# Start-up rework: input loads redistributed between the SP and ScalarE queues, TensorE warm-up matmuls, an early Exp on ScalarE, and a later half_gate step

A Trainium2 kernel in raw Bass, reviewed for correctness before it was run.

## The reference

~~~python
import numpy as np
import jax
import jax.numpy as jnp
def _softmax(x, axis=-1):
    return jax.nn.softmax(x, axis=axis)
def _gelu(x):
    return jax.nn.gelu(x, approximate=True)
def _silu(x):
    return jax.nn.silu(x)
def _sigmoid(x):
    return jax.nn.sigmoid(x)
def _layernorm(x, axis=-1, eps=1e-05):
    m = jnp.mean(x, axis=axis, keepdims=True)
    v = jnp.var(x, axis=axis, keepdims=True)
    return (x - m) / jnp.sqrt(v + eps)
def _scatter_add(tgt, idx, src, axis=0):
    return tgt.at[idx].add(src)
def _segment_sum(src, seg, n):
    return jax.ops.segment_sum(src, seg, n)
kernel_name = 'mk_seq_preln_d1_jaxref_r8_70b0e6'
def setup_inputs(seed: int=0):
    np.random.seed(seed)
    _w = jnp.asarray
    def _L0_attn_setup():
        import jax, jax.numpy as jnp
        import numpy as np
        B, S, E = (2, 256, 256)
        H = 16
        D = E // H
        def _rope(x):
            s, d = (x.shape[1], x.shape[3])
            pos = jnp.arange(s, dtype=jnp.float32)[:, None]
            theta = jnp.repeat(-jnp.arange(0, d, 2, dtype=jnp.float32) / d, 2)
            theta = jnp.power(10000.0, theta)
            angles = pos * theta[None, :]
            cos = jnp.cos(angles)[None, :, None, :]
            sin = jnp.sin(angles)[None, :, None, :]
            x_shift = jnp.stack((-x[..., 1::2], x[..., ::2]), axis=-1).reshape(x.shape)
            return x * cos + x_shift * sin
        key = jax.random.key(seed)
        ks = jax.random.split(key, 9)
        sc = 1.0 / np.sqrt(E)
        return {'x': jax.random.normal(ks[0], (B, S, E), jnp.float32), 'Wq': jax.random.normal(ks[1], (E, E), jnp.float32) * sc, 'bq': jax.random.normal(ks[2], (E,), jnp.float32) * 0.01, 'Wk': jax.random.normal(ks[3], (E, E), jnp.float32) * sc, 'bk': jax.random.normal(ks[4], (E,), jnp.float32) * 0.01, 'Wv': jax.random.normal(ks[5], (E, E), jnp.float32) * sc, 'bv': jax.random.normal(ks[6], (E,), jnp.float32) * 0.01, 'Wo': jax.random.normal(ks[7], (E, E), jnp.float32) * sc, 'bo': jax.random.normal(ks[8], (E,), jnp.float32) * 0.01}
    _L0_attn_in = _L0_attn_setup()
    def _L0_ffn_setup():
        import jax, jax.numpy as jnp
        import numpy as np
        B, S, H, I = (1, 64, 256, 768)
        def _quantized_matmul(x, w, scale):
            wq = w.astype(jnp.float8_e4m3fn).astype(x.dtype)
            y = jnp.einsum('bsi,io->bso', x, wq)
            return y * scale
        key = jax.random.key(seed)
        ks = jax.random.split(key, 7)
        return {'x': jax.random.normal(ks[0], (B, S, H), dtype=jnp.float32), 'gate_w': jax.random.normal(ks[1], (H, I), dtype=jnp.float32) * 0.02, 'up_w': jax.random.normal(ks[2], (H, I), dtype=jnp.float32) * 0.02, 'down_w': jax.random.normal(ks[3], (I, H), dtype=jnp.float32) * 0.02, 'gate_scale': jax.random.uniform(ks[4], (I,), dtype=jnp.float32, minval=0.5, maxval=1.5), 'up_scale': jax.random.uniform(ks[5], (I,), dtype=jnp.float32, minval=0.5, maxval=1.5), 'down_scale': jax.random.uniform(ks[6], (H,), dtype=jnp.float32, minval=0.5, maxval=1.5)}
    _L0_ffn_in = _L0_ffn_setup()
    _d = {'L0_attn_x': _L0_attn_in['x'], 'L0_attn_Wq': _L0_attn_in['Wq'], 'L0_attn_bq': _L0_attn_in['bq'], 'L0_attn_Wk': _L0_attn_in['Wk'], 'L0_attn_bk': _L0_attn_in['bk'], 'L0_attn_Wv': _L0_attn_in['Wv'], 'L0_attn_bv': _L0_attn_in['bv'], 'L0_attn_Wo': _L0_attn_in['Wo'], 'L0_attn_bo': _L0_attn_in['bo'], 'L0_ffn_gate_w': _L0_ffn_in['gate_w'], 'L0_ffn_up_w': _L0_ffn_in['up_w'], 'L0_ffn_down_w': _L0_ffn_in['down_w'], 'L0_ffn_gate_scale': _L0_ffn_in['gate_scale'], 'L0_ffn_up_scale': _L0_ffn_in['up_scale'], 'L0_ffn_down_scale': _L0_ffn_in['down_scale']}
    _x0 = _d['L0_attn_x']
    _d['L0_attn_x'] = jax.random.normal(jax.random.fold_in(jax.random.key(seed), 1), (1, 1024, 256), dtype=_x0.dtype)
    del _x0
    return _d
def reference(L0_attn_x, L0_attn_Wq, L0_attn_bq, L0_attn_Wk, L0_attn_bk, L0_attn_Wv, L0_attn_bv, L0_attn_Wo, L0_attn_bo, L0_ffn_gate_w, L0_ffn_up_w, L0_ffn_down_w, L0_ffn_gate_scale, L0_ffn_up_scale, L0_ffn_down_scale):
    def _L0_attn_ref(x, Wq, bq, Wk, bk, Wv, bv, Wo, bo):
        import jax, jax.numpy as jnp
        import numpy as np
        B, S, E = (2, 256, 256)
        H = 16
        D = E // H
        def _rope(x):
            s, d = (x.shape[1], x.shape[3])
            pos = jnp.arange(s, dtype=jnp.float32)[:, None]
            theta = jnp.repeat(-jnp.arange(0, d, 2, dtype=jnp.float32) / d, 2)
            theta = jnp.power(10000.0, theta)
            angles = pos * theta[None, :]
            cos = jnp.cos(angles)[None, :, None, :]
            sin = jnp.sin(angles)[None, :, None, :]
            x_shift = jnp.stack((-x[..., 1::2], x[..., ::2]), axis=-1).reshape(x.shape)
            return x * cos + x_shift * sin
        b, s, e = x.shape
        xq = (jnp.einsum('bse,fe->bsf', x, Wq) + bq).reshape(b, s, H, D)
        xk = (jnp.einsum('bse,fe->bsf', x, Wk) + bk).reshape(b, s, H, D)
        xv = (jnp.einsum('bse,fe->bsf', x, Wv) + bv).reshape(b, s, H, D)
        xq = _rope(xq)
        xk = _rope(xk)
        scores = jnp.einsum('bqhd,bkhd->bhqk', xq, xk) / jnp.sqrt(jnp.float32(D))
        causal = jnp.triu(jnp.ones((s, s), bool), k=1)
        scores = jnp.where(causal[None, None], -jnp.inf, scores)
        attn = jax.nn.softmax(scores, axis=-1)
        out = jnp.einsum('bhqk,bkhd->bqhd', attn, xv).reshape(b, s, e)
        return jnp.einsum('bse,fe->bsf', out, Wo) + bo
    def _L0_ffn_ref(x, gate_w, up_w, down_w, gate_scale, up_scale, down_scale):
        import jax, jax.numpy as jnp
        import numpy as np
        B, S, H, I = (1, 64, 256, 768)
        def _quantized_matmul(x, w, scale):
            wq = w.astype(jnp.float8_e4m3fn).astype(x.dtype)
            y = jnp.einsum('bsi,io->bso', x, wq)
            return y * scale
        gate = jax.nn.silu(_quantized_matmul(x, gate_w, gate_scale))
        up = _quantized_matmul(x, up_w, up_scale)
        fuse = gate * up
        return _quantized_matmul(fuse, down_w, down_scale)
    x = L0_attn_x
    x = x + _L0_attn_ref(_layernorm(x, axis=-1), L0_attn_Wq, L0_attn_bq, L0_attn_Wk, L0_attn_bk, L0_attn_Wv, L0_attn_bv, L0_attn_Wo, L0_attn_bo)
    x = x + _L0_ffn_ref(_layernorm(x, axis=-1), L0_ffn_gate_w, L0_ffn_up_w, L0_ffn_down_w, L0_ffn_gate_scale, L0_ffn_up_scale, L0_ffn_down_scale)
    return x
_drawn_inputs = setup_inputs
def setup_inputs(seed=0):
    import zlib
    import numpy as np
    out = dict(_drawn_inputs(seed))
    spreads = {}
    factors = {'L0_attn_bq': 33.177,
     'L0_attn_bk': 31.291,
     'L0_attn_bv': 5.721,
     'L0_attn_bo': 5.959,
     'L0_ffn_gate_scale': 5.342,
     'L0_ffn_up_scale': 6.194,
     'L0_ffn_down_scale': 6.024}
    for name, (base, spread) in spreads.items():
        noise = np.random.default_rng([zlib.crc32(name.encode()), seed]).standard_normal(out[name].shape)
        drawn = base * np.exp(spread * noise) if base else spread * noise
        out[name] = jnp.asarray(drawn.astype(out[name].dtype))
    for name, factor in factors.items():
        out[name] = (out[name] * factor).astype(out[name].dtype)
    return out
~~~

## The kernel before

This version passed the check below.

Parts that the change does not touch are left out, as marked.

~~~python
import numpy as np
import concourse.bass as bass
from concourse import mybir
from concourse.alu_op_type import AluOpType as ALU
from contextlib import ExitStack
P = 128
PATIENCE = {}
FAVOUR = {}
STACKS_BY_DVE = [4 * t for t in range(8)]
COS_BY_DVE = []
SPREAD_BY_DVE = []
MAX_AHEAD = 3
ROUND_AT = 60000.0
SECOND_PASS = list(range(8))
class Plan:
    HOP, HOP_TO_PE = 200.0, 290.0
    HOP_SAME = 80.0
    def __init__(self, patience, favour):
        self.steps, self.last = {}, {}
        self.patience, self.favour = patience, favour
    def add(self, step, engine, ns, after=(), banks=0, keeps=False, frees=None, late=0.0):
        kind = step[0]
        after = [a for a in after if a is not None]
        if kind in self.last:
            after.append(self.last[kind])
        self.steps[step] = (engine, ns, after, banks, frees, late)
        self.last[kind] = step
    @staticmethod
    def choose(bank_free, banks, t):
        if banks == 2:
            pairs = [(max(t, bank_free[b][0], bank_free[b + 1][0]), b) for b in range(0, 8, 2)
                     if b in bank_free and b + 1 in bank_free]
            return [min(pairs)[1], min(pairs)[1] + 1] if pairs else None
        singles = [(max(t, bank_free[b][0]), b ^ 1 in bank_free, b) for b in bank_free]
        return [min(singles)[2]] if singles else None
    def solve(self):
        steps = self.steps
        behind, users = {}, {k: [] for k in steps}
# ... lines 39 to 57 left out
        while ready:
            starts = {}
            for k in ready:
                engine, ns, after, banks, frees, late = steps[k]
                t = free_at.get(engine, 0.0)
                for a in after:
                    hop = ((0.0 if a[0] == k[0] or engine == "tensor" else self.HOP_SAME) if steps[a][0] == engine
                           else self.HOP_TO_PE if engine == "tensor" else self.HOP)
                    t = max(t, end[a] + hop)
                if banks:
# ... lines 68 to 95 left out
def plan_steps(T, TC, NG, G, FK, C, units, pieces, exps, first_piece, first_exp, first_pv, weight_pieces):
    p = Plan(PATIENCE, FAVOUR)
    NC = T // TC
    def at(kind, n):
        return (kind, n) if n >= 0 else None
    def by_stack(n):
        return ("stack_dve" if n in STACKS_BY_DVE else "stack_act", n)
    all_stacks = [by_stack(n) for n in range(4 * T)]
    for t in range(T):
        p.add(("x_in", t), f"dma_x{t}", 2700.0 + 1500.0 * min(t, 4))
    for i in range(4):
        p.add(("w_in", i), f"dma_w{i}", 4300.0 + 1500.0 * i)
    for i in range(3):
        p.add(("turn_w", i), "tensor", 700.0, [("w_in", i)], banks=1)
        p.add(("w_copy", i), "scalar", 478.0, [("turn_w", i)], frees=("turn_w", i))
    p.add(("turn_w", 3), "tensor", 430.0, [("w_in", 3)], banks=1)
    p.add(("w_copy", 3), "scalar", 478.0, [("turn_w", 3), ("w_copy", 2)], frees=("turn_w", 3))
    for t in range(T):
        p.add(("stats", t), "vector", 335.0, [("x_in", t), at("mean", t - 2)])
        p.add(("mean", t), "vector", 80.0, [("stats", t), at("xn", t - 2)])
        p.add(("eps", t), "vector", 65.0, [("mean", t)])
        p.add(("power", t), "gpsimd", 464.0, [("eps", t)])
        p.add(("xn", t), "vector", 323.0, [("power", t), at("turn_xn", t - 2)])
        p.add(("bo", t), "gpsimd", 687.0, [("xn", t), at("bo", t - 1)])
        p.add(("turn_xn", t), "tensor", 220.0, [("xn", t)], banks=1)
        p.add(("xn_copy", t), "scalar", 264.0, [("turn_xn", t), at("v", t - 4)], frees=("turn_xn", t))
        p.add(("qk", t), "tensor", 1710.0, [("xn_copy", t), ("w_copy", 1)], banks=1)
        p.add(("bias", t), "vector", 600.0, [("qk", t), at("rope", t - 2)], frees=("qk", t))
        p.add(("v", t), "tensor", 860.0, [("qk", t), ("w_copy", 2)], banks=1)
        p.add(("bias_v", t), "vector", 335.0, [("v", t)], frees=("v", t))
        cos_dve = t in COS_BY_DVE
        if cos_dve:
            p.add(("rope_cos", t), "vector", 600.0, [("bias", t), at("rope_sum", t - 2)])
        p.add(("rope", t), "gpsimd", 1700.0 if cos_dve else 2830.0, [("bias", t), at("rope_sum", t - 2)])
        p.add(("rope_sum", t), "vector", 600.0, [("rope", t), ("rope_cos", t) if cos_dve else None, at("rest", t - 2)])
        spread = t in SPREAD_BY_DVE
        p.add(("p1", t), "scalar", 530.0 if spread else 1380.0, [("rope_sum", t), at("turn_stack", 4 * (t - 2) + 3)])
        p.add(("rest", t), "vector", 660.0, [("p1", t), at("p3", t - 2)])
        if spread:
            p.add(("spread", t), "vector", 400.0, [("p1", t)])
        p.add(("p2", t), "scalar", 960.0, [("rest", t)])
        p.add(("p3", t), "gpsimd", 1200.0, [("p2", t)])
        for b in range(4):
            n = 4 * t + b
            p.add(("turn_stack", n), "tensor", 450.0, [("p3", t), ("spread", t) if spread else None, at("turn_stack", n - 1)], banks=1)
            if n in STACKS_BY_DVE:
                p.add(("stack_dve", n), "vector", 600.0, [("turn_stack", n)], frees=("turn_stack", n))
            else:
                p.add(("stack_act", n), "scalar", 904.0, [("turn_stack", n)], frees=("turn_stack", n))
    N = len(weight_pieces)
# ... lines 146 to 153 left out
    for u, (c, g) in enumerate(units):
# ... lines 155 to 164 left out
        p.add(("shift_in", u), "sync", 200.0, [("shift_copy", u)], late=2300.0)
    for v, u in enumerate(SECOND_PASS):
        c, g = units[u]
        for m, (j, pair, q0) in enumerate(exps[v]):
            e, n = first_exp[v] + m, first_pv[v] + j
            p.add(("score", v, m), "tensor", 2 * (C - q0) / 2.4 + 6.0,
# ... lines 171 to 174 left out
            if pair == 1:
                if j >= TC * c:
                    p.add(("mask", v, j), "gpsimd", 600.0, [("exp", v, m)])
                p.add(("pv", v, j), "tensor", 940.0 * (C - q0) / C,
                      [("exp", v, m), ("mask", v, j) if j >= TC * c else None,
                       ("bias_v", TC * (c + 1) - 1), ("o_copy", v - 1) if v and j == 0 else None],
                      banks=1 if j == 0 else 0)
        p.add(("o_copy", v), "scalar", 478.0, [("pv", v, exps[v][-1][0]), at("turn_o", v - 2)], frees=("pv", v, 0))
        p.add(("turn_o", v), "tensor", 440.0, [("o_copy", v), ("turn_w", 3)], banks=1)
        p.add(("norm", v), "vector", 630.0, [("turn_o", v), at("norm", v - 1)], frees=("turn_o", v))
    for t in range(T):
# ... lines 186 to 188 left out
        p.add(("project", t), "tensor", 880.0, [("attn_copy", t), ("w_copy", 3)], banks=1)
        p.add(("resid", t), "vector", 335.0, [("project", t), ("bo", T - 1)], frees=("project", t))
        p.add(("stats2", t), "vector", 335.0, [("resid", t), at("mean2", t - 2)])
        p.add(("mean2", t), "vector", 80.0, [("stats2", t), at("xn2", t - 2)])
        p.add(("eps2", t), "vector", 65.0, [("mean2", t)])
        p.add(("power2", t), "gpsimd", 464.0, [("eps2", t)])
        p.add(("xn2", t), "vector", 323.0, [("power2", t), at("turn_xn2", t - 2)])
        p.add(("turn_xn2", t), "tensor", 220.0, [("xn2", t)], banks=1)
        free = [("up", FK * c - 1)] if c else []
        p.add(("xh", t), "scalar", 264.0, [("turn_xn2", t)] + free)
        p.add(("xl", t), "vector", 335.0, [("xh", t)], frees=("turn_xn2", t))
    for n in range(FK * NC):
# ... lines 201 to 206 left out
        p.add(("fh", n), "scalar", 520.0, [("fuse", n), at("down", n - 2)])
        p.add(("fl", n), "gpsimd", 1225.0, [("fh", n)])
        p.add(("down", n), "tensor", 900.0, [("fl", n), at("scaled", 2 * c - 1) if it == 0 else None],
              banks=2 if it == 0 else 0)
    for c in range(NC):
        for b in range(2):
            k = 2 * c + b
            p.add(("scaled", k), "vector", 600.0, [("down", FK * (c + 1) - 1), at("out", k - 2)],
                  frees=("down", FK * c) if b else None)
            p.add(("out", k), "gpsimd", 1225.0, [("scaled", k), at("store", k - 2)])
            p.add(("store", k), "sync", 100.0, [("out", k)], late=2300.0)
    return p.solve()
def chunk_done(units, c):
    return max(v for v, u in enumerate(SECOND_PASS) if units[u][0] == c) + 1
def flat(lists, first, n, kind):
    if n < 0:
        return None
# ... lines 224 to 227 left out
def build(nc, x, Wq, bq, Wk, bk, Wv, bv, Wo, bo, gate_w, up_w, down_w, gate_scale, up_scale,
          down_scale, cos_t, sin_t, causal, ident, out):
    fp32, bf16, fp32r, i32 = mybir.dt.float32, mybir.dt.bfloat16, mybir.dt.float32r, mybir.dt.int32
    ACT = mybir.ActivationFunctionType
    AX = mybir.AxisListType
    S, E = x.shape[1], x.shape[2]
    H, D = 16, 16
    F = gate_w.shape[1]
    T = S // P
    EK = E // P
    FK = F // P
    C = 512
    NC = S // C
    TC = C // P
    G = 4
    NG = H // G
    SCALE = 1.0 / float(np.sqrt(D))
    STACK = 6 * D
    ROWS = STACK + 2
    X_LOADS = [(0, 1), (1, 2), (2, 4), (4, T)]
# ... lines 248 to 267 left out
    WP = 384
# ... lines 269 to 274 left out
    ctx = ExitStack()
    with ctx:
        def sb(name, shape, dt=fp32, scope=ctx):
            return scope.enter_context(nc.sbuf_tensor(name, shape, dt))
        def sem(name):
            return ctx.enter_context(nc.semaphore(name))
        x_sb = sb("x_sb", [P, T, E])
        q_stack = sb("q_stack", [P, H, S], bf16)
        k_stack = sb("k_stack", [P, H, S], bf16)
        v_ones = sb("v_ones", [P, T, H, 32])
        probs = sb("probs", [P, 2, G, C])
        wo_t = sb("wo_t", [P, EK, E])
        w_gate = sb("w_gate", [P, EK, F], fp32r)
        w_up = sb("w_up", [P, EK, F], fp32r)
        w_down = sb("w_down", [P, FK, E], fp32r)
        causal_sb = sb("causal_sb", [P, C])
        ident_sb = sb("ident_sb", [P, P])
        ident_bf = sb("ident_bf", [P, P], bf16)
        ones_row = sb("ones_row", [2, S], bf16)
        bo_bc = sb("bo_bc", [P, E])
        down_bc = sb("down_bc", [P, E])
        gate_col = sb("gate_col", [P, FK])
        up_col = sb("up_col", [P, FK])
        half_gate = sb("half_gate", [P, FK])
        half_gu = sb("half_gu", [P, FK])
        w_raw = sb("w_raw", [P, 2, WP])
        w_exp = sb("w_exp", [P, 2, WP])
        w_chk = sb("w_chk", [P, WP])
        maxes = sb("maxes", [P, 2, 2, G * TC])
        max_all = sb("max_all", [P, 2, G * TC])
        neg_max = sb("neg_max", [P, 2, TC, 2, G], bf16)
        max_rows = sb("max_rows", [2 * G, 2, C], bf16)
        max_junk = sb("max_junk", [P, 4, C], bf16)
        stats = sb("stats", [P, 2, 6])
        mean_var = sb("mean_var", [P, 2, 2])
        var_eps = sb("var_eps", [P, 2, 1])
        rstd = sb("rstd", [P, 2, 1])
# ... lines 312 to 317 left out
        loaded = ExitStack()
        w_in = sb("w_in", [P, 4, EK, E], scope=loaded)
        loaded.close()
        attn_s = sb("attn_s", [P, T, E])
        o_sb = sb("o_sb", [P, 2, C])
        early = ExitStack()
        def sa(name, shape, dt=fp32):
            return sb(name, shape, dt, early)
        w_t = sa("w_t", [P, EK, 3 * E])
        bias_bc = sa("bias_bc", [P, 3 * E])
        cos_sb = sa("cos_sb", [P, T, D])
        sin_sb = sa("sin_sb", [P, T, D])
        xn = sa("xn", [P, 2, E])
        xn_t = sa("xn_t", [P, 4, EK, P])
# ... lines 332 to 340 left out
        xh = sb("xh", [P, EK, C], fp32r)
        xl = sb("xl", [P, EK, C], fp32r)
        tanh_sb = sb("tanh_sb", [P, 2, C])
        gated = sb("gated", [P, 2, C])
        fuse = sb("fuse", [P, 2, C])
        fh = sb("fh", [P, 2, C], fp32r)
        fl = sb("fl", [P, 2, C], fp32r)
        scaled = sb("scaled", [P, 2, 2, E])
        out_sb = sb("out_sb", [P, 2, 2, E])
        ps = ctx.enter_context(nc.psum_tensor("ps", [P, 8, C], fp32))
        x_in = [sem(f"x_in{n}") for n in range(len(X_LOADS))]
        qkv_w_in = [sem(f"qkv_w_in{i}") for i in range(3)]
        wo_in, bias_in, rope_in = sem("wo_in"), sem("bias_in"), sem("rope_in")
        ident_in, mask_in, scale_in, bo_in, ones_in = (sem("ident_in"), sem("mask_in"), sem("scale_in"),
                                                       sem("bo_in"), sem("ones_in"))
        raw_in = [sem(f"raw_in{i}") for i in range(2)]
        shift_in = [sem(f"shift_in{u}") for u in range(len(units))]
        stored = [sem(f"stored{k}") for k in range(2 * NC)]
        half_set, ones_set, v_pads_set, ident_ready = (sem("half_set"), sem("ones_set"), sem("v_pads_set"),
                                                       sem("ident_ready"))
        w_turned, w_copied = sem("w_turned"), sem("w_copied")
        stats_ready, mean_ready, stats2_ready, mean2_ready = (sem("stats_ready"), sem("mean_ready"),
                                                              sem("stats2_ready"), sem("mean2_ready"))
        var_ready, rstd_ready, xn_ready, bo_added = sem("var_ready"), sem("rstd_ready"), sem("xn_ready"), sem("bo_added")
        xn_turned, xn_copied, qk_done, v_done = sem("xn_turned"), sem("xn_copied"), sem("qk_done"), sem("v_done")
        qk_biased, v_biased = sem("qk_biased"), sem("v_biased")
        rope_mul, rope_done = sem("rope_mul"), sem("rope_done")
        p1_ready, rest_ready, p2_ready, p3_ready = (sem("p1_ready"), sem("rest_ready"),
                                                    sem("p2_ready"), sem("p3_ready"))
        p1_spread, rope_cos_done, stack_turned = sem("p1_spread"), sem("rope_cos_done"), sem("stack_turned")
        stack_dve, stack_act = sem("stack_dve"), sem("stack_act")
        exponent_ready, magic_ready, piece_cut = sem("exponent_ready"), sem("magic_ready"), sem("piece_cut")
        piece_checked, piece_rounded = sem("piece_checked"), sem("piece_rounded")
        max_scored, max_taken = sem("max_scored"), sem("max_taken")
        neg_ready, shift_turned, shift_copied = sem("neg_ready"), sem("shift_turned"), sem("shift_copied")
        scored, exp_done, masked = sem("scored"), sem("exp_done"), sem("masked")
        pv_done, o_copied, o_turned, normed = sem("pv_done"), sem("o_copied"), sem("o_turned"), sem("normed")
# ... lines 378 to 387 left out
        w_dst = [w_gate, w_up, w_down]
        piece_width = [min(WP, w_dst[m].shape[2] - c0) for m, _, c0 in weight_pieces]
        def heads(buf, n, side):
            return buf[:, n % 2, side * E:(side + 1) * E].rearrange("p (h d) -> p h d", d=D)
        def blocks(n, side, which):
            return parts[:, n % 2, side * H:(side + 1) * H, which[side], :]
        def spread(src, dst):
            return src if dst.shape[2] == 1 else src.to_broadcast(dst.shape)
        def one(buf, n, side):
            return heads(buf, n, side).unsqueeze(2)
        def stack_copy(n):
            t, b = divmod(n, 4)
            return ((q_stack, k_stack)[b // 2][0:STACK, 8 * (b % 2):8 * (b % 2) + 8, t * P:(t + 1) * P],
                    ps[0:STACK, banks_of["turn_stack", n][0], :].bitcast(bf16).rearrange("p (h s) -> p h s", h=8))
        def dve_stacks(tiles):
            return len([n for n in STACKS_BY_DVE if n < 4 * tiles])
        @block.sync
        def _(sp):
            for n, (t0, t1) in enumerate(X_LOADS):
                sp.dma_start(x_sb[:, t0:t1, :], x[0, t0 * P:t1 * P, :].rearrange("(t p) e -> p t e", p=P)
                             ).then_inc(x_in[n], 16)
                if n < 3:
                    sp.dma_start(w_in[:, n, :, :], (Wq, Wk, Wv)[n].rearrange("(b p) e -> p b e", p=P)
                                 ).then_inc(qkv_w_in[n], 16)
            sp.dma_start(w_in[:, 3, :, :], Wo.rearrange("(b p) e -> p b e", p=P)).then_inc(wo_in, 16)
            sp.dma_start(causal_sb[:, :], causal).then_inc(mask_in, 16)
            sp.wait_ge(ones_set, 1)
            sp.dma_start(k_stack[STACK:ROWS, :, :],
                         ones_row[:, :].unsqueeze(1).to_broadcast([2, H, S])).then_inc(ones_in, 16)
            for step in order["sync"]:
                kind, n = step
                if kind == "raw":
                    m, kt, c0 = weight_pieces[n]
                    if n >= 2:
                        sp.wait_ge(piece_rounded, n - 1)
                    sp.dma_start(w_raw[:, n % 2, 0:piece_width[n]],
                                 (gate_w, up_w, down_w)[m][kt * P:(kt + 1) * P, c0:c0 + piece_width[n]]
                                 ).then_inc(raw_in[n % 2], 16)
                elif kind == "shift_in":
                    c, g = units[n]
                    sp.wait_ge(shift_copied, n + 1)
                    for p in range(2):
                        sp.dma_start(q_stack[STACK + p:STACK + p + 1, g * G:(g + 1) * G, c * C:(c + 1) * C],
                                     max_rows[p * G:(p + 1) * G, n % 2, :]).then_inc(shift_in[n], 16)
                elif kind == "store":
                    t = 2 * n
                    sp.wait_ge(out_ready, n + 1)
                    sp.dma_start(out[0, t * P:(t + 2) * P, :].rearrange("(t p) e -> p t e", p=P),
                                 out_sb[:, n % 2, :, :]).then_inc(stored[n], 16)
            for s in stored:
                sp.wait_ge(s, 16)
        @block.gpsimd
        def _(pool):
            nc.gpsimd.memset(minus_half[:, :], -0.5).then_inc(half_set, 1)
            pool.wait_ge(half_set, 1)
            nc.gpsimd.memset(ones_row[:, :], 1.0).then_inc(ones_set, 1)
            pool.wait_ge(ones_set, 1)
            for step in order["gpsimd"]:
                kind, n = step[:2]
                if kind == "power":
                    pool.wait_ge(var_ready, n + 1)
                    nc.gpsimd.tensor_tensor(rstd[:, n % 2, :], var_eps[:, n % 2, :], minus_half[:, :],
                                            ALU.pow).then_inc(rstd_ready, 1)
                elif kind == "bo":
                    if n == 0:
                        pool.wait_ge(bo_in, 16)
                    pool.wait_ge(xn_ready, n + 1)
                    nc.gpsimd.tensor_tensor(x_sb[:, n, :], x_sb[:, n, :], bo_bc[:, :], ALU.add).then_inc(bo_added, 1)
                elif kind == "rope":
                    if n == 0:
                        pool.wait_ge(rope_in, 32)
                    pool.wait_ge(qk_biased, n + 1)
                    if n >= 2:
                        pool.wait_ge(rope_done, n - 1)
                    v = qk[:, n % 2, :].rearrange("p (h i two) -> p h i two", two=2, i=D // 2)
                    o = qk_sin[:, n % 2, :].rearrange("p (h i two) -> p h i two", two=2, i=D // 2)
                    s = sin_sb[:, n, :].rearrange("p (i two) -> p i two", two=2)
                    if n not in COS_BY_DVE:
                        nc.gpsimd.tensor_tensor(qk_cos[:, n % 2, :].rearrange("p (h d) -> p h d", d=D),
                                                qk[:, n % 2, :].rearrange("p (h d) -> p h d", d=D),
                                                cos_sb[:, n, :].unsqueeze(1).to_broadcast([P, 2 * H, D]), ALU.mult)
                    for a in range(2):
                        last = nc.gpsimd.tensor_tensor(o[:, :, :, a], v[:, :, :, 1 - a],
                                                       s[:, :, a].unsqueeze(1).to_broadcast([P, 2 * H, D // 2]), ALU.mult)
                    last.then_inc(rope_mul, 1)
                elif kind == "p3":
                    pool.wait_ge(p2_ready, n + 1)
                    for side in range(2):
                        last = nc.gpsimd.tensor_tensor(blocks(n, side, P3_BLOCKS), one(rest, n, side),
                                                       blocks(n, side, P2_FIRST), ALU.subtract)
                    last.then_inc(p3_ready, 1)
                elif kind == "round":
                    raw, e = w_raw[:, n % 2, 0:piece_width[n]], w_exp[:, n % 2, 0:piece_width[n]]
                    pool.wait_ge(magic_ready, n + 1)
                    nc.gpsimd.tensor_tensor(raw, raw, e, ALU.add).then_inc(piece_cut, 1)
                    pool.wait_ge(piece_cut, 2 * n + 1)
                    nc.gpsimd.tensor_tensor(raw, raw, e, ALU.subtract).then_inc(piece_cut, 1)
                elif kind == "rounded":
                    m, kt, c0 = weight_pieces[n]
                    w = piece_width[n]
                    pool.wait_ge(piece_checked, n + 1)
                    nc.gpsimd.tensor_tensor(w_dst[m][:, kt, c0:c0 + w], w_raw[:, n % 2, 0:w], w_chk[:, 0:w],
                                            ALU.add).then_inc(piece_rounded, 1)
                elif kind == "mask":
# ... lines 492 to 496 left out
                    block_ = probs[:, k % 2, :, i * P:(i + 1) * P]
                    nc.gpsimd.affine_select(out=block_, in_=block_, compare_op=ALU.is_ge, fill=0.0, base=0,
                                            pattern=[[0, G], [1, P]], channel_multiplier=-1).then_inc(masked, 1)
                elif kind == "power2":
                    pool.wait_ge(var2_ready, n + 1)
                    nc.gpsimd.tensor_tensor(rstd2[:, n % 2, :], var_eps2[:, n % 2, :], minus_half[:, :],
                                            ALU.pow).then_inc(rstd2_ready, 1)
                elif kind == "fl":
                    pool.wait_ge(fh_ready, n + 1)
                    nc.gpsimd.tensor_tensor(fl[:, n % 2, :], fuse[:, n % 2, :], fh[:, n % 2, :].bitcast(fp32),
                                            ALU.subtract).then_inc(fl_ready, 1)
                elif kind == "out":
                    pool.wait_ge(scaled_done, n + 1)
                    if n >= 2:
                        pool.wait_ge(stored[n - 2], 16)
                    nc.gpsimd.tensor_tensor(out_sb[:, n % 2, :, :], scaled[:, n % 2, :, :],
                                            x_sb[:, 2 * n:2 * n + 2, :], ALU.add).then_inc(out_ready, 1)
        @block.scalar
        def _(act):
            act.dma_start(ident_sb[:, :], ident).then_inc(ident_in, 16)
            for i, b in enumerate((bq, bk, bv)):
                act.dma_start(bias_bc[:, i * E:(i + 1) * E],
                              b.rearrange("(a n) -> a n", a=1).to_broadcast([P, E])).then_inc(bias_in, 16)
            act.dma_start(cos_sb[:, :, :], cos_t.rearrange("(t p) d -> p t d", p=P)).then_inc(rope_in, 16)
            act.dma_start(sin_sb[:, :, :], sin_t.rearrange("(t p) d -> p t d", p=P)).then_inc(rope_in, 16)
            act.dma_start(bo_bc[:, :], bo.rearrange("(a n) -> a n", a=1).to_broadcast([P, E])).then_inc(bo_in, 16)
            act.dma_start(down_bc[:, :], down_scale.rearrange("(a n) -> a n", a=1).to_broadcast([P, E])).then_inc(scale_in, 16)
            act.dma_start(gate_col[:, :], gate_scale.rearrange("(a p) -> p a", p=P),
                          allow_slow_non_contiguous=True).then_inc(scale_in, 16)
            act.dma_start(up_col[:, :], up_scale.rearrange("(a p) -> p a", p=P),
                          allow_slow_non_contiguous=True).then_inc(scale_in, 16)
            act.wait_ge(ident_in, 16)
            nc.scalar.copy(ident_bf[:, :], ident_sb[:, :]).then_inc(ident_ready, 1)
            for step in order["scalar"]:
                kind, n = step[:2]
                if kind == "w_copy":
                    act.wait_ge(w_turned, n + 1)
                    dst = w_t[:, :, n * E:(n + 1) * E] if n < 3 else wo_t[:, :, :]
                    nc.scalar.copy(dst, ps[:, banks_of["turn_w", n][0], :].rearrange("p (k f) -> p k f", k=EK)
                                   ).then_inc(w_copied, 1)
                elif kind == "xn_copy":
                    act.wait_ge(xn_turned, n + 1)
                    if n >= 4:
                        act.wait_ge(v_done, n - 3)
                    nc.scalar.copy(xn_t[:, n % 4, :, :],
                                   ps[:, banks_of["turn_xn", n][0], 0:EK * P].rearrange("p (k s) -> p k s", k=EK)
                                   ).then_inc(xn_copied, 1)
                elif kind == "p1":
                    act.wait_ge(rope_done, n + 1)
                    if n >= 2:
                        act.wait_ge(stack_turned, 4 * (n - 1))
                    for side in range(2):
                        dst = blocks(n, side, P1_FIRST if n in SPREAD_BY_DVE else P1_BLOCKS)
                        last = nc.scalar.copy(dst, spread(one(qk_rot, n, side), dst))
                    last.then_inc(p1_ready, 1)
# ... lines 552 to 609 left out
        def _(dve):
            n_steps = [0]
            def then_wait(ins):
                n_steps[0] += 1
                ins.then_inc(dve_step, 1)
# ... lines 615 to 617 left out
            for step in order["vector"]:
                kind, n = step[:2]
                if kind == "stats":
                    dve.wait_ge(x_in[[t1 > n for _, t1 in X_LOADS].index(True)], 16)
                    if n >= 2:
                        dve.wait_ge(mean_ready, n - 1)
# ... lines 624 to 632 left out
                elif kind == "xn":
# ... lines 634 to 636 left out
                    nc.vector.tensor_scalar(xn[:, n % 2, :], x_sb[:, n, :], mean_var[:, n % 2, 0:1], rstd[:, n % 2, :],
                                            ALU.subtract, ALU.mult).then_inc(xn_ready, 1)
                elif kind == "bias":
                    if n == 0:
                        dve.wait_ge(bias_in, 48)
                    dve.wait_ge(qk_done, n + 1)
                    if n >= 2:
                        dve.wait_ge(rope_mul, n - 1)
                    nc.vector.tensor_tensor(qk[:, n % 2, :], ps[:, banks_of["qk", n][0], :], bias_bc[:, 0:2 * E],
                                            ALU.add).then_inc(qk_biased, 1)
                elif kind == "bias_v":
                    dve.wait_ge(v_done, n + 1)
                    nc.vector.tensor_tensor(v_ones[:, n, :, 0:D],
                                            ps[:, banks_of["v", n][0], 0:E].rearrange("p (h d) -> p h d", d=D),
                                            bias_bc[:, 2 * E:3 * E].rearrange("p (h d) -> p h d", d=D), ALU.add).then_inc(v_biased, 1)
                elif kind == "rope_cos":
                    dve.wait_ge(qk_biased, n + 1)
# ... lines 654 to 703 left out
                elif kind == "taken":
# ... lines 705 to 716 left out
                    if diagonal:
                        nc.vector.tensor_tensor_reduce(
                            out=max_junk[:, k % 4, 0:w], in0=ps[:, bank, 0:w], in1=causal_sb[:, C - w:C],
                            scale=1.0, scalar=-3.0e38, op0=ALU.add, op1=ALU.max,
                            accum_out=maxes[:, u % 2, k0 // C, col:col + 1]).then_inc(max_taken, 1)
                    else:
                        nc.vector.reduce_max(maxes[:, u % 2, k0 // C, col:col + 1], ps[:, bank, 0:w],
                                             AX.X).then_inc(max_taken, 1)
# ... lines 725 to 737 left out
                elif kind == "norm":
# ... lines 739 to 742 left out
                    nc.vector.tensor_tensor(attn_s[:, TC * c:TC * (c + 1), g * G * D:(g + 1) * G * D]
                                            .rearrange("p t (h d) -> p t h d", d=D), o[:, :, :, 0:D],
                                            inv_sum[:, n % 2, :, :].unsqueeze(3).to_broadcast([P, TC, G, D]),
                                            ALU.mult).then_inc(normed, 1)
                elif kind == "resid":
# ... lines 748 to 782 left out
                elif kind == "fuse":
                    it = n % FK
                    if n == 0:
                        then_wait(nc.vector.tensor_tensor(half_gu[:, :], half_gate[:, :], up_col[:, :], ALU.mult))
                    dve.wait_ge(up_done, n + 1)
                    dve.wait_ge(gated_done, n + 1)
                    if n >= 2:
                        dve.wait_ge(fl_ready, n - 1)
                    nc.vector.scalar_tensor_tensor(fuse[:, n % 2, :], gated[:, n % 2, :], half_gu[:, it:it + 1],
                                                   ps[:, banks_of["up", n][0], :], ALU.mult, ALU.mult).then_inc(fuse_done, 1)
                elif kind == "scaled":
                    c, b = divmod(n, 2)
                    dve.wait_ge(down_done, FK * (c + 1))
                    if n >= 2:
                        dve.wait_ge(out_ready, n - 1)
                    nc.vector.tensor_tensor(scaled[:, b, :, :],
                                            ps[:, banks_of["down", FK * c][b], :].rearrange("p (t e) -> p t e", t=2),
                                            down_bc[:, :].unsqueeze(1).to_broadcast([P, 2, E]), ALU.mult).then_inc(scaled_done, 1)
                if step == ("bias", 0):
                    dve.wait_ge(scale_in, 48)
                    then_wait(nc.vector.tensor_scalar(half_gate[:, :], gate_col[:, :], 0.5, None, ALU.mult))
        @block.tensor
        def _(pe):
            empties = {"w_copy": w_copied, "xn_copy": xn_copied, "bias": qk_biased,
                       "bias_v": v_biased, "shift_copy": shift_copied, "o_copy": o_copied, "norm": normed,
                       "attn_copy": attn_copied, "resid": resid_done, "xl": xl_ready, "gated": gated_done,
                       "fuse": fuse_done,
                       "scaled": scaled_done}
            def emptied(step):
                if step[0] == "taken":
                    return max_taken, first_piece[step[1]] + step[2] + 1
                if step[0] == "exp":
                    return exp_done, first_exp[step[1]] + step[2] + 1
                if step[0] == "stack_dve":
                    return stack_dve, len([n for n in STACKS_BY_DVE if n <= step[1]])
                if step[0] == "stack_act":
                    return stack_act, step[1] + 1 - len([n for n in STACKS_BY_DVE if n <= step[1]])
                return empties[step[0]], step[1] + 1
            for step in order["tensor"]:
                kind, n = step[:2]
                bank = banks_of.get(step, [None])
                for last_user in former.get(step, []):
                    if last_user:
                        pe.wait_ge(*emptied(last_user))
                if kind == "turn_w":
                    if n == 0:
                        pe.wait_ge(ident_in, 16)
                    pe.wait_ge(qkv_w_in[n] if n < 3 else wo_in, 16)
                    for k in range(EK):
                        for b in range(EK):
                            o = (k * EK + b) * P
                            last = nc.tensor.transpose(ps[:, bank[0], o:o + P], w_in[:, n, b, k * P:(k + 1) * P], ident_sb[:, :])
                    last.then_inc(w_turned, 1)
                elif kind == "turn_xn":
                    if n == 0:
                        pe.wait_ge(ident_in, 16)
                    pe.wait_ge(xn_ready, n + 1)
# ... lines 840 to 870 left out
                elif kind == "max":
# ... lines 872 to 879 left out
                    nc.tensor.matmul(ps[:, bank[0], 0:w], q_stack[0:STACK, g * G + h, t * P:(t + 1) * P],
                                     k_stack[0:STACK, g * G + h, k0:k0 + w], start=True, stop=True).then_inc(max_scored, 1)
                elif kind == "shift":
                    pe.wait_ge(neg_ready, n + 1)
# ... lines 884 to 887 left out
                elif kind == "score":
# ... lines 889 to 895 left out
                    for i in range(2):
                        h = g * G + 2 * pair + i
                        last = nc.tensor.matmul(ps[:, bank[i], q0:C], k_stack[0:ROWS, h, j * P:(j + 1) * P],
                                                q_stack[0:ROWS, h, c * C + q0:(c + 1) * C], start=True, stop=True)
                    last.then_inc(scored, 1)
                elif kind == "pv":
# ... lines 902 to 969 left out
_INS = ['L0_attn_x', 'L0_attn_Wq', 'L0_attn_bq', 'L0_attn_Wk', 'L0_attn_bk', 'L0_attn_Wv', 'L0_attn_bv',
        'L0_attn_Wo', 'L0_attn_bo', 'L0_ffn_gate_w', 'L0_ffn_up_w', 'L0_ffn_down_w', 'L0_ffn_gate_scale',
        'L0_ffn_up_scale', 'L0_ffn_down_scale']
def _constants():
    S, D, C = 1024, 16, 512
# ... lines 975 to 982 left out
def kernel(**inputs):
# ... lines 984 to 987 left out
    for name, a in [(n, inputs[n]) for n in _INS] + list(_constants().items()):
        a = np.ascontiguousarray(a)
        arrays[f"in_{name}_dram"] = a
        args.append(nc.dram_tensor(f"in_{name}_dram", a.shape, mybir.dt.from_np(a.dtype), kind="ExternalInput").ap())
    out = nc.dram_tensor("out_0_dram", (1, 1024, 256), mybir.dt.float32, kind="ExternalOutput").ap()
# ... lines 993 to 996 left out
~~~

## The change

The change shortens the start of the kernel. Most small loads leave the ScalarE queue, so that ScalarE issues only the identity and Wk loads, and SP loads x, the weights, biases and tables in the order in which they are needed. A zeroed `warm` tile feeds eight throwaway matmuls that bring TensorE's clock up while the first loads are in flight, and a one-element Exp brings the activation table in early. The `half_gate` product moves to after the last QK bias, so that VectorE does not wait for the late scale loads at tile 0.

~~~diff
--- before.py
+++ after.py
@@ -8,8 +8,9 @@
 FAVOUR = {}
 STACKS_BY_DVE = [4 * t for t in range(8)]
 COS_BY_DVE = []
 SPREAD_BY_DVE = []
+WARM_UP = 8
 MAX_AHEAD = 3
 ROUND_AT = 60000.0
 SECOND_PASS = list(range(8))
 class Plan:
@@ -289,8 +290,9 @@
         w_down = sb("w_down", [P, FK, E], fp32r)
         causal_sb = sb("causal_sb", [P, C])
         ident_sb = sb("ident_sb", [P, P])
         ident_bf = sb("ident_bf", [P, P], bf16)
+        warm = sb("warm", [P, C], bf16)
         ones_row = sb("ones_row", [2, S], bf16)
         bo_bc = sb("bo_bc", [P, E])
         down_bc = sb("down_bc", [P, E])
         gate_col = sb("gate_col", [P, FK])
@@ -355,8 +357,9 @@
                                                        sem("bo_in"), sem("ones_in"))
         raw_in = [sem(f"raw_in{i}") for i in range(2)]
         shift_in = [sem(f"shift_in{u}") for u in range(len(units))]
         stored = [sem(f"stored{k}") for k in range(2 * NC)]
+        warm_set = sem("warm_set")
         half_set, ones_set, v_pads_set, ident_ready = (sem("half_set"), sem("ones_set"), sem("v_pads_set"),
                                                        sem("ident_ready"))
         w_turned, w_copied = sem("w_turned"), sem("w_copied")
         stats_ready, mean_ready, stats2_ready, mean2_ready = (sem("stats_ready"), sem("mean_ready"),
@@ -402,16 +405,37 @@
         def dve_stacks(tiles):
             return len([n for n in STACKS_BY_DVE if n < 4 * tiles])
         @block.sync
         def _(sp):
-            for n, (t0, t1) in enumerate(X_LOADS):
+            def load_x(n):
+                t0, t1 = X_LOADS[n]
                 sp.dma_start(x_sb[:, t0:t1, :], x[0, t0 * P:t1 * P, :].rearrange("(t p) e -> p t e", p=P)
                              ).then_inc(x_in[n], 16)
-                if n < 3:
-                    sp.dma_start(w_in[:, n, :, :], (Wq, Wk, Wv)[n].rearrange("(b p) e -> p b e", p=P)
-                                 ).then_inc(qkv_w_in[n], 16)
-            sp.dma_start(w_in[:, 3, :, :], Wo.rearrange("(b p) e -> p b e", p=P)).then_inc(wo_in, 16)
+            def load_w(n):
+                sp.dma_start(w_in[:, n, :, :], (Wq, Wk, Wv, Wo)[n].rearrange("(b p) e -> p b e", p=P)
+                             ).then_inc(qkv_w_in[n] if n < 3 else wo_in, 16)
+            def load_bias(n):
+                sp.dma_start(bias_bc[:, n * E:(n + 1) * E],
+                             (bq, bk, bv)[n].rearrange("(a n) -> a n", a=1).to_broadcast([P, E])).then_inc(bias_in, 16)
+            load_x(0)
+            load_w(0)
+            load_x(1)
+            load_bias(0)
+            load_bias(1)
+            load_w(2)
+            load_bias(2)
+            sp.dma_start(cos_sb[:, :, :], cos_t.rearrange("(t p) d -> p t d", p=P)).then_inc(rope_in, 16)
+            sp.dma_start(sin_sb[:, :, :], sin_t.rearrange("(t p) d -> p t d", p=P)).then_inc(rope_in, 16)
+            load_x(2)
+            load_x(3)
+            sp.dma_start(bo_bc[:, :], bo.rearrange("(a n) -> a n", a=1).to_broadcast([P, E])).then_inc(bo_in, 16)
+            load_w(3)
             sp.dma_start(causal_sb[:, :], causal).then_inc(mask_in, 16)
+            sp.dma_start(down_bc[:, :], down_scale.rearrange("(a n) -> a n", a=1).to_broadcast([P, E])).then_inc(scale_in, 16)
+            sp.dma_start(gate_col[:, :], gate_scale.rearrange("(a p) -> p a", p=P),
+                         allow_slow_non_contiguous=True).then_inc(scale_in, 16)
+            sp.dma_start(up_col[:, :], up_scale.rearrange("(a p) -> p a", p=P),
+                         allow_slow_non_contiguous=True).then_inc(scale_in, 16)
             sp.wait_ge(ones_set, 1)
             sp.dma_start(k_stack[STACK:ROWS, :, :],
                          ones_row[:, :].unsqueeze(1).to_broadcast([2, H, S])).then_inc(ones_in, 16)
             for step in order["sync"]:
@@ -437,8 +461,9 @@
             for s in stored:
                 sp.wait_ge(s, 16)
         @block.gpsimd
         def _(pool):
+            nc.gpsimd.memset(warm[:, :], 0.0).then_inc(warm_set, 1)
             nc.gpsimd.memset(minus_half[:, :], -0.5).then_inc(half_set, 1)
             pool.wait_ge(half_set, 1)
             nc.gpsimd.memset(ones_row[:, :], 1.0).then_inc(ones_set, 1)
             pool.wait_ge(ones_set, 1)
@@ -513,19 +538,11 @@
                                             x_sb[:, 2 * n:2 * n + 2, :], ALU.add).then_inc(out_ready, 1)
         @block.scalar
         def _(act):
             act.dma_start(ident_sb[:, :], ident).then_inc(ident_in, 16)
-            for i, b in enumerate((bq, bk, bv)):
-                act.dma_start(bias_bc[:, i * E:(i + 1) * E],
-                              b.rearrange("(a n) -> a n", a=1).to_broadcast([P, E])).then_inc(bias_in, 16)
-            act.dma_start(cos_sb[:, :, :], cos_t.rearrange("(t p) d -> p t d", p=P)).then_inc(rope_in, 16)
-            act.dma_start(sin_sb[:, :, :], sin_t.rearrange("(t p) d -> p t d", p=P)).then_inc(rope_in, 16)
-            act.dma_start(bo_bc[:, :], bo.rearrange("(a n) -> a n", a=1).to_broadcast([P, E])).then_inc(bo_in, 16)
-            act.dma_start(down_bc[:, :], down_scale.rearrange("(a n) -> a n", a=1).to_broadcast([P, E])).then_inc(scale_in, 16)
-            act.dma_start(gate_col[:, :], gate_scale.rearrange("(a p) -> p a", p=P),
-                          allow_slow_non_contiguous=True).then_inc(scale_in, 16)
-            act.dma_start(up_col[:, :], up_scale.rearrange("(a p) -> p a", p=P),
-                          allow_slow_non_contiguous=True).then_inc(scale_in, 16)
+            act.dma_start(w_in[:, 1, :, :], Wk.rearrange("(b p) e -> p b e", p=P)).then_inc(qkv_w_in[1], 16)
+            act.wait_ge(warm_set, 1)
+            nc.scalar.activation(warm[0:1, 0:1], warm[0:1, 1:2], ACT.Exp)
             act.wait_ge(ident_in, 16)
             nc.scalar.copy(ident_bf[:, :], ident_sb[:, :]).then_inc(ident_ready, 1)
             for step in order["scalar"]:
                 kind, n = step[:2]
@@ -797,9 +814,9 @@
                         dve.wait_ge(out_ready, n - 1)
                     nc.vector.tensor_tensor(scaled[:, b, :, :],
                                             ps[:, banks_of["down", FK * c][b], :].rearrange("p (t e) -> p t e", t=2),
                                             down_bc[:, :].unsqueeze(1).to_broadcast([P, 2, E]), ALU.mult).then_inc(scaled_done, 1)
-                if step == ("bias", 0):
+                if step == ("bias", T - 1):
                     dve.wait_ge(scale_in, 48)
                     then_wait(nc.vector.tensor_scalar(half_gate[:, :], gate_col[:, :], 0.5, None, ALU.mult))
         @block.tensor
         def _(pe):
@@ -817,8 +834,11 @@
                     return stack_dve, len([n for n in STACKS_BY_DVE if n <= step[1]])
                 if step[0] == "stack_act":
                     return stack_act, step[1] + 1 - len([n for n in STACKS_BY_DVE if n <= step[1]])
                 return empties[step[0]], step[1] + 1
+            pe.wait_ge(warm_set, 1)
+            for _ in range(WARM_UP):
+                nc.tensor.matmul(ps[:, 7, :], warm[:, 0:P], warm[:, :], start=True, stop=True)
             for step in order["tensor"]:
                 kind, n = step[:2]
                 bank = banks_of.get(step, [None])
                 for last_user in former.get(step, []):
~~~

## The check

The check is the build for the chip, then a run in the instruction-level simulator with its race detector on. The run must end, and the outputs must be finite and agree with the reference within bounds. The ways it can end:

A. it passes
B. a data race: two accesses to the same memory (SBUF, PSUM or DRAM) that nothing orders, a PSUM bank conflict among them
C. a semaphore race: a wait that different increments can meet, or an increment or clear that is not ordered with a wait and can change what the wait sees
D. deadlock or hang: instructions wait on each other for ever, whether the build finds the cycle, the simulator stops, or the run times out
E. NaN or inf turns up in an output or on the way
F. wrong values: finite, but they differ from the reference by more than the check allows
G. a read of memory that was never written or still holds another tile's data, or an access out of bounds
H. the build refuses the kernel: no space, an operand or instruction that the hardware rules do not allow, or a check of the builder such as low-precision accumulation
I. the chip stops the program with an error

## The review, before the run

**`warm` (least trusted).** GpSimd writes the whole tile once, with `nc.gpsimd.memset(warm[:, :], 0.0).then_inc(warm_set, 1)`. Two engines then pass the same gate, `wait_ge(warm_set, 1)`.

- TensorE runs `nc.tensor.matmul(ps[:, 7, :], warm[:, 0:P], warm[:, :], ...)` eight times. Each matmul reads every partition and all 512 columns, and columns 0 to 127 also serve as weights.
- ScalarE runs `nc.scalar.activation(warm[0:1, 0:1], warm[0:1, 1:2], ACT.Exp)`. It reads column 1 and writes column 0 of partition 0 in the same tile.

The memset is ordered before both. Nothing orders the two against each other. The activation carries no `then_inc`, the matmuls carry none, and neither engine waits for the other at that point. ScalarE's earlier instructions are only two DMA issues, and TensorE has none.

Element `warm[0, 0]` is therefore written by ScalarE while all eight matmuls may read it, both as stationary and as moving operand. The Trainium skill's "Trainium Architecture — The Big Picture" says engines run in parallel and synchronise only through semaphores.

The overlap is also real in time. Eight 512-column matmuls on a cold array take about 8 × 427 ns = 3.4 µs, by the cold gap in "TensorE: Matmul & The Clock Gate". The Exp starts at the same semaphore value, and even a table load of a microsecond or two lands its write inside that span.

The value is harmless: exp(0) = 1 replaces a 0, and the product in bank 7 is discarded. The detector judges accesses, not use, so this is a read and a write of the same bytes without order.

**PSUM bank 7.** The warm-up writes come first in TensorE's program. Any planned user of bank 7 is first written by TensorE, later in the same queue, with `start=True` or a transpose. A reader waits on that later instruction, and TensorE completes matmuls in order. Safe.

**DMA semaphores.**
- `bias_in` gets 3 × 16 = 48 and is waited at 48.
- `rope_in` gets 32 and is waited at 32.
- `scale_in` gets 48 and is waited at 48.
- `bo_in`, `wo_in`, `mask_in`, each `x_in[n]` and each `qkv_w_in[n]` get one 16. Wk now comes from ScalarE on `qkv_w_in[1]`, and SP skips `load_w(1)`.

Every wait on these three shared semaphores, `bias_in`, `rope_in` and `scale_in`, asks for its full total, so no partial mix can satisfy it.

**Missing or doubled loads.** X pieces 0 to 3, Wq, Wv and Wo, three biases, cos, sin, bo, causal and three scale tensors are on SP; ident and Wk are on ScalarE. Each is loaded once.

**Deadlock.** SP issues all these loads before its first wait, `sp.wait_ge(ones_set, 1)`. GpSimd's first three memsets depend on no other engine. The plan and so the engine orders are unchanged. Safe.

**`half_gate`.** It is now written after `("bias", T - 1)`, with a wait for 48 and `then_wait`. `fuse` step 0 reads it on VectorE. The hidden tanh step presumably reads it on ScalarE, reached through `xl` and the gate matmuls. `resid` depends on `("bo", T - 1)`, which needs the last `xn`, and the whole chunk-0 attention precedes the FFN. The last bias should come well before. Small residual risk.

**`w_in` over `attn_s`.** Wo arrives later, but `turn_w` 3 waits for `wo_in`, and `turn_o` follows `turn_w` 3 in the plan before `norm` writes `attn_s`. Safe.

**Space.** `warm` adds 1 KiB per partition. A rough sum of the visible tiles and the likely hidden ones comes close to the usable size, so a refusal is possible but not likely.

**Shapes and dtypes.** bf16 [128,128] by [128,512] into a full fp32 bank is legal. Zero input gives finite output everywhere.

Chances: A 5%, B 88%, C 1%, D 1%, E 0.5%, F 0.5%, G 1%, H 2.5%, I 0.5%.

Forecast: B

## The result

The version failed with a data race.

~~~text
RaceCondition: Single-core race (core 0)
WRITE(warm) without proper synchronization with prior op READ(warm) which is PE instruction #8, but this WRITE is only synchronized with PE instructions through #0.
Prior Instruction I-2099 :  PE Matmult out=[dt.float32@ps_set+3584:[[4096, 128], [1, 512]]] in=[dt.bfloat16@warm_set:[[512, 128], [1, 512]], dt.bfloat16@warm_set:[[512, 128], [1, 128]]] start_tensor_calc=True stop_tensor_calc=True tile_size=(128, 128) tile_position=(0, 0) 
Current Instruction I-439 : ACT Activation wait:S[warm_set]>=1 out=[dt.bfloat16@warm_set:[[512, 1], [1, 1]]] in=[dt.bfloat16@warm_set+1:[[512, 1], [1, 1]], 0, 1, 0] func=ActivationFunctionType.Exp 
~~~

## The repair

A later version passed the same check. Against the failing version:

~~~diff
--- before.py
+++ after.py
@@ -286,18 +286,19 @@
         probs = sb("probs", [P, 2, G, C])
         wo_t = sb("wo_t", [P, EK, E])
         w_gate = sb("w_gate", [P, EK, F], fp32r)
         w_up = sb("w_up", [P, EK, F], fp32r)
         w_down = sb("w_down", [P, FK, E], fp32r)
         causal_sb = sb("causal_sb", [P, C])
         ident_sb = sb("ident_sb", [P, P])
         ident_bf = sb("ident_bf", [P, P], bf16)
         warm = sb("warm", [P, C], bf16)
+        exp_of_zero = sb("exp_of_zero", [1, 1])
         ones_row = sb("ones_row", [2, S], bf16)
         bo_bc = sb("bo_bc", [P, E])
         down_bc = sb("down_bc", [P, E])
         gate_col = sb("gate_col", [P, FK])
         up_col = sb("up_col", [P, FK])
         half_gate = sb("half_gate", [P, FK])
         half_gu = sb("half_gu", [P, FK])
         w_raw = sb("w_raw", [P, 2, WP])
         w_exp = sb("w_exp", [P, 2, WP])
@@ -535,19 +536,19 @@
                     if n >= 2:
                         pool.wait_ge(stored[n - 2], 16)
                     nc.gpsimd.tensor_tensor(out_sb[:, n % 2, :, :], scaled[:, n % 2, :, :],
                                             x_sb[:, 2 * n:2 * n + 2, :], ALU.add).then_inc(out_ready, 1)
         @block.scalar
         def _(act):
             act.dma_start(ident_sb[:, :], ident).then_inc(ident_in, 16)
             act.dma_start(w_in[:, 1, :, :], Wk.rearrange("(b p) e -> p b e", p=P)).then_inc(qkv_w_in[1], 16)
             act.wait_ge(warm_set, 1)
-            nc.scalar.activation(warm[0:1, 0:1], warm[0:1, 1:2], ACT.Exp)
+            nc.scalar.activation(exp_of_zero[:, :], warm[0:1, 0:1], ACT.Exp)
             act.wait_ge(ident_in, 16)
             nc.scalar.copy(ident_bf[:, :], ident_sb[:, :]).then_inc(ident_ready, 1)
             for step in order["scalar"]:
                 kind, n = step[:2]
                 if kind == "w_copy":
                     act.wait_ge(w_turned, n + 1)
                     dst = w_t[:, :, n * E:(n + 1) * E] if n < 3 else wo_t[:, :, :]
                     nc.scalar.copy(dst, ps[:, banks_of["turn_w", n][0], :].rearrange("p (k f) -> p k f", k=EK)
                                    ).then_inc(w_copied, 1)
~~~

## Which parts matter

Each of these was run through the same check:

- only the part of the repair at lines 295 to 295 (from `ones_row = sb("ones_row", [2, S], bf16)`) of the failing version: failed with a data race, as before

## Why

**The fault.** The change makes one tile, `warm`, serve two engines. GpSimd fills it with `nc.gpsimd.memset(warm[:, :], 0.0).then_inc(warm_set, 1)`. TensorE waits with `pe.wait_ge(warm_set, 1)` and then issues `nc.tensor.matmul(ps[:, 7, :], warm[:, 0:P], warm[:, :], start=True, stop=True)` eight times. ScalarE waits with `act.wait_ge(warm_set, 1)` and then runs `nc.scalar.activation(warm[0:1, 0:1], warm[0:1, 1:2], ACT.Exp)`.

The two waits put both consumers after the memset. They say nothing about the order of the consumers between themselves. The matmuls carry no `then_inc`, and ScalarE has waited on nothing that TensorE signals.

**How the message comes about.** The activation's output is printed as `dt.bfloat16@warm_set:[[512, 1], [1, 1]]`, which is one element, `warm[0, 0]`. The matmul's two inputs are `[[512, 128], [1, 512]]` and `[[512, 128], [1, 128]]`, both starting at the same place, so `warm[0, 0]` lies in the moving operand and in the stationary one. Its output at offset 3584 is 7 × 512, the start of bank 7, so this is a warm-up matmul.

The only wait printed with the activation is `S[warm_set]>=1`. The detector therefore finds no order between the matmul and this write, and reports that it `is only synchronized with PE instructions through #0`. The earlier access is a read by PE instruction #8. The fault is a write after a read with nothing between them.

**The repair.** The line that removes it is the activation itself: `nc.scalar.activation(exp_of_zero[:, :], warm[0:1, 0:1], ACT.Exp)`. ScalarE now only reads `warm`, and these two engines' reads of that SBUF tile need no order. The one write to `warm` left in the code shown is the memset, which precedes both readers through `warm_set`.

The new output tile is touched by no other instruction in the code shown, so the write conflicts with nothing. This cures the fault instead of hiding it, because the shared bytes are no longer written after the memset.

The allocation `exp_of_zero = sb("exp_of_zero", [1, 1])` only supplies the name. Run alone, it failed with a data race as before, which shows that the extra tile and any shift of layout do nothing by themselves. The activation line cannot stand without the allocation, and that half alone was not run.

Moving the activation's input from column 1 to column 0 has no part in it. The memset covers both columns, and the matmuls only read.

The rest of the original change stayed in the passing version untouched: the loads spread over SP and ScalarE, the eight warm-up matmuls into bank 7, and the later `half_gate`. The loads and the later `half_gate` had no part in the report; the warm-up matmuls are the reading side of the race, but they needed no change once nothing wrote to `warm` after the memset.

**What is not settled.** The message does not say whether the activation and the matmuls overlapped in simulated time. It states only that no synchronisation orders them. Making ScalarE wait for a TensorE increment on the last warm-up matmul should also remove the race, at the cost of holding the Exp back until then; that was not run.

## On a chip

Probably only the checker objects. By the code, the worst case puts exp(0), about 1, in place of one 0 in operands whose product goes to bank 7 as scratch. That holds if every later use of bank 7 starts with an overwriting TensorE instruction, which the code shown does not cover in full; no chip run is shown.

## The review in hindsight

The review named the exact pair and the right letter. The step that decided it was to treat the semaphore as ordering the producer against each consumer, and then to ask separately about the consumers: "The memset is ordered before both. Nothing orders the two against each other." It also noticed that one consumer writes the shared tile.

One flaw is real, though it did not affect the outcome. "The overlap is also real in time" rests on an estimate that the message neither confirms nor needs, since the detector reports missing synchronisation. The estimate also took "a table load of a microsecond or two", while the skill's page "ScalarE: Activation LUTs" gives about 2.7 µs for a switch to another set. That leaves less of the 3.4 µs window, although by these figures the write would still fall inside it.

The remaining places it closed or called small risks (DMA counts, bank 7, `half_gate`) were unchanged in the version that passed, and space still sufficed with one more small tile.

## What to carry to other kernels

When one semaphore releases several engines on the same SBUF tile, check whether every one of them only reads. If one also writes bytes that another touches, even a single throwaway element, it needs an order against the others or an output of its own. Give the discarded results of warm-up and table-preload instructions a separate scratch destination or an order against the other accesses to those bytes, because the race detector compares accesses and ignores whether the value is ever used.
